# A change to a kernel

A Trainium2 kernel in raw Bass. Each change is traced through the code before it is run; then its result is given, and at the end why.

## The inputs

From the reference program:

~~~python
kernel_name = 'mk_seq_preln_d1_jaxref_r8_c4ad2c'
~~~

The reference program's inputs, by name, type and shape:

~~~text
L0_attn_x: float32 [8, 512, 128]
L0_attn_Wq: float32 [128, 16, 64]
L0_attn_bq: float32 [16, 64]
L0_attn_Wk: float32 [128, 16, 64]
L0_attn_bk: float32 [16, 64]
L0_attn_Wv: float32 [128, 16, 64]
L0_attn_bv: float32 [16, 64]
L0_attn_Wo: float32 [16, 64, 128]
L0_attn_bo: float32 [128]
L0_attn_gamma: float32 [128]
L0_attn_beta: float32 [128]
L0_ffn_router_w: float32 [64, 128]
L0_ffn_e_bias: float32 [64]
L0_ffn_Wg: float32 [64, 128, 64]
L0_ffn_Wu: float32 [64, 128, 64]
L0_ffn_Wd: float32 [64, 64, 128]
L0_ffn_SWg: float32 [128, 128]
L0_ffn_SWu: float32 [128, 128]
L0_ffn_SWd: float32 [128, 128]
~~~

## The kernel

This version passes the check below. Parts that the changes do not touch are left out, as marked.

~~~python
from contextlib import ExitStack
import concourse.bass as bass
from concourse import mybir
P = 128
F32 = mybir.dt.float32
F16 = mybir.dt.float16
BF16 = mybir.dt.bfloat16
ALU = mybir.AluOpType
ACT = mybir.ActivationFunctionType
AX = mybir.AxisListType
B, S, D = 8, 512, 128
H, K = 16, 64
HP = H // 2
PAIRS = B * HP
QT = S // P
TOK = B * S
NT = TOK // P
E, G, TOPG, TOPK = 64, 8, 4, 8
# ... lines 19 to 58 left out
def layer(nc, x, Wq, bq, Wk, bk, Wv, bv, Wo, bo, gamma, beta, router_w, e_bias,
          Wg, Wu, Wd, SWg, SWu, SWd, out):
    with ExitStack() as ctx:
        def sem(name):
            return ctx.enter_context(nc.semaphore(name))
# ... lines 64 to 66 left out
        def take(words, at=None):
            if at is None:
                at = top[0]
                top[0] += words
                assert top[0] <= ARENA, top[0]
            return arena[:, at:at + words]
        def f16(ap):
            return ap.bitcast(F16)
        xn = take(NT * D).rearrange("p (t d) -> p t d", t=NT)
        xT_hi_at, xT_lo_at = top[0], top[0] + TOK // 2
# ... lines 77 to 87 left out
        wq_hi, wq_lo, wk_hi, wk_lo, wv_hi, wv_lo = (
# ... lines 89 to 99 left out
        numlo_at = top[0]
# ... lines 101 to 111 left out
        raw_q, raw_k = (take(H * K, num_at + i * H * K) for i in range(2))
# ... lines 113 to 117 left out
        stat = take(8 * NT).rearrange("p (k t) -> p k t", k=8)
# ... lines 119 to 146 left out
        for ring in (fT_hi, fT_lo):
            ring.append(f16(take(S // 2)))
        top[0] = stack_at + 2 * 2 * 4 * S // 2
        coef_rows.append(take(S)[0:E, :])
        prod = take(2 * S).rearrange("p (r q) -> p r q", r=2)
        hid = take(6 * S, num_at).rearrange("p (r q) -> p r q", r=6)
        hid_hi, hid_lo = (f16(take(6 * S // 2)).rearrange("p (r q) -> p r q", r=6) for _ in range(2))
        ysb = take(S)
        assert top[0] <= stack_at + 4 * 2 * 4 * S // 2 + 2 * 4 * S // 2
        coef_hbm = [nc.dram_tensor(f"coef_rows{i}", (E, S), F32, kind="Internal").ap() for i in range(2)]
        bank = [ctx.enter_context(nc.psum_tensor(f"bank{i}", [P, 1024], F32)) for i in range(4)]
        ps8 = [bank[i // 2][:, (i % 2) * 512:(i % 2) * 512 + 512] for i in range(8)]
        ps_st = [ps8[0], ps8[1], ps8[2]]
        ps_ctx = ps8[3]
        ps_proj = ps8[6]
        ps_turn = ps8[7]
        ps_gate = [ps8[4], ps8[0], ps8[1]]
        ps_up = [ps8[5], ps8[2], ps8[6]]
        ps_down = ps8[3]
        in_x0 = sem("in_x0")
        in_x = sem("in_x")
        in_qk = sem("in_qk")
        in_vo = sem("in_vo")
        in_rest = sem("in_rest")
        w_in = [sem("w_in0"), sem("w_in1")]
        w_hi_done = sem("w_hi_done")
        w_split = sem("w_split")
        dve_step = sem("dve_step")
        act_step = sem("act_step")
        bv_spread = sem("bv_spread")
        a_norm = sem("a_norm")
        a_shift = sem("a_shift")
# ... lines 179 to 184 left out
        a_rstd = sem("a_rstd")
        qk_proj = sem("qk_proj")
        qk_hi = sem("qk_hi")
        qk_lo = sem("qk_lo")
# ... lines 189 to 193 left out
        max_done = sem("max_done")
# ... lines 195 to 245 left out
        def bank_c(m):
            return ps_turn
# ... lines 248 to 251 left out
        def work(m):
            return work_0 if m == 0 else work_n
        def x2(m):
            return xn[:, m * QT:(m + 1) * QT, :]
        def sfc(m):
            return tiles4(halves(xf)[0] if m == 0 else sfc_n)
# ... lines 258 to 268 stand in the diff
            for p, s in pieces:
                run(p, p % HP, p // HP, (s,))
        def wait(eng, s, value):
            if isinstance(value, int) and value <= 0:
                return
            eng.wait_ge(s, value)
        def upto(value, most):
            return min(value, most) if isinstance(value, int) else value
        def valid(pair, off=0):
            return not isinstance(pair, int) or 0 <= pair + off < PAIRS
        def steps(run, eng):
            for p in range(-3, FIRST):
                run(p, p % UNROLL, p // HP)
            with eng.Fori(0, (LOOP_END - FIRST) // UNROLL) as i:
                for u in range(UNROLL):
                    run(i * UNROLL + (FIRST + u), (FIRST + u) % UNROLL, i + (FIRST + u) // HP)
            for p in range(LOOP_END, PAIRS):
                run(p, p % UNROLL, p // HP)
        def batch_of(u, batch, off):
            return (u + off) % HP, batch + (u + off) // HP
        def blocks(eng, run):
            for n in range(B):
                run(n, n % 2, n == B - 1)
        block = ctx.enter_context(nc.Block())
        @block.sync
        def _(sp):
            xv = x.rearrange("b (t p) d -> p (b t) d", p=P)
            def vector(dst, src, done):
                with nc.allow_non_contiguous_dma(reason="small vectors"):
                    sp.dma_start(dst, src.rearrange("h k -> (h k)").rearrange("(n p) -> p n", p=P)).then_inc(done, 16)
            sp.dma_start(xn[:, 0:QT, :], xv[:, 0:QT, :]).then_inc(in_x0, 16)
            sp.dma_start(raw_q, Wq.rearrange("d h k -> d (h k)")).then_inc(in_qk, 16)
# ... lines 301 to 307 stand in the diff
                             Wo.rearrange("h k d -> (h k) d").rearrange("(n p) d -> p n d", p=P)).then_inc(in_vo, 16)
            def load_rest():
                vector(bv_c, bv, in_rest)
                for dst, src in ((gamma_b, gamma), (beta_b, beta), (bo_b, bo), (ebias_b, e_bias)):
                    sp.dma_start(dst, src.partition_broadcast(P)).then_inc(in_rest, 16)
# ... lines 313 to 318 stand in the diff
                return slice(n, n + 1) if isinstance(n, int) else bass.ds(n, 1)
            def load_x(m, r):
                sp.dma_start(xin[r], xb[rows(m)].rearrange("o p t d -> p (o t) d")).then_inc(x_in[r], 16)
            def turn(p, u):
                if valid(p, -2):
                    sp.wait_ge(ctx_lo, p - 2 + 1)
                    wait(sp, y_ps, p - 4 + 1)
                    for dst, src in ((ctxT_hi, ctx_h), (ctxT_lo, ctx_l)):
                        sp.dma_start_transpose(dst[:, u % 2, :].rearrange("p (t q) -> p t q", t=QT),
                                               src).then_inc(turned[u % 2], 16)
            def spread(r, k):
                for h in range(2):
                    sp.dma_start(coef_b[h * EXPERT:(h + 1) * EXPERT, (k - 1) % 4, :],
                                 coef_hbm[r][2 * k - 2 + h:2 * k - 1 + h, :].broadcast_to([EXPERT, S])
                                 ).then_inc(coef_in[(k - 1) % 4], 16)
            def run(p, u, batch):
                t = p + 3
                if p == ROUTE_0 - 1:
                    sp.wait_ge(scores_t, 8 * (p - 1))
                    load_x(0, 0)
                if valid(t):
                    wait(sp, scores_t, 8 * p)
                    r, z, odd = (u + 3) % 4, (u + 3) % 2, (u + 3) % 2
                    sp.wait_ge(qk_lo, 2 * t + 2)
                    for h in range(2):
                        a = flat[h * K:(h + 1) * K, z, :, :]
                        high, low = stack[0:K, r, h, :, :], stack[K:P, r, h, :, :]
                        if h == 0:
                            sp.dma_start(high[:, Q1:Q2 + 1, :], a[:, ZQH:ZQH + 1, :].broadcast_to([K, 2, S])).then_inc(stacked[odd], 16)
                            sp.dma_start(high[:, K1:K2 + 1, :], a[:, ZKH:ZKL + 1, :]).then_inc(stacked[odd], 16)
                            sp.dma_start(low[:, Q1:K1 + 1:2, :], a[:, ZQL:ZKH + 1:2, :]).then_inc(stacked[odd], 16)
# ... lines 350 to 359 stand in the diff
                    sp.wait_ge(scores_t, 8 * (PAIRS - 2))
                    sp.wait_ge(coef_out, 16)
                    for k in (1, 2):
                        spread(0, k)
                turn(p, u)
                w = p + 2
                if u % 2 == 0 and (not isinstance(w, int) or 0 <= w < PAIRS):
                    v, vb = batch_of(u, batch, 2)
                    tile, r = vb * (HP // 2) + v // 2 + 1, (v // 2 + 1) % 2
                    wait(sp, w_split, tile - 1)
                    j = tile - 1
                    e2 = slice(2 * j, 2 * j + 2) if isinstance(j, int) else bass.ds(j * 2, 2)
                    for n, src in enumerate((Wg, Wu)):
                        sp.dma_start(w_raw[:, r, n, :].rearrange("p (e i) -> p e i", e=2),
                                     src[e2].rearrange("e h i -> h e i")).then_inc(w_in[r], 16)
                    sp.dma_start(w_raw[:, r, 2, :], Wd[e2].rearrange("e i h -> (e i) h")).then_inc(w_in[r], 16)
            for p in range(-3, PAIRS):
                run(p, p % HP, p // HP)
            def send(n, r):
                sp.wait_ge(out_ready, n + 1)
                sp.dma_start(ov[rows(n)].rearrange("o p t d -> p (o t) d"), x2(n)).then_inc(out_sent, 16)
            def run_block(n, r, last):
                if n > 0:
                    sp.wait_ge(coef_sb, n + 1)
                    sp.dma_start(coef_hbm[r], coef_rows[r]).then_inc(coef_out, 16)
                    sp.wait_ge(coef_out, n * 16 + 16)
                for k in range(1 if n > 0 else 3, TILES):
                    if k > 4:
                        sp.wait_ge(prod_done, n * TILES + (k - 3))
                    elif n > 0:
                        sp.wait_ge(prod_done, n * TILES + (k - 4))
# ... lines 391 to 400 left out
            blocks(sp, run_block)
            send(B - 1, (B - 1) % 2)
            sp.wait_ge(out_sent, 16 * B)
        @block.gpsimd
        def _(pool):
# ... lines 406 to 410 left out
            pool.memset(v_hi[:, :, :, :, K:K + 1], 1.0).then_inc(pool_const, 1)
            pool.memset(half_pow, -0.5).then_inc(pool_const, 1)
            pool.memset(half_pow_a, -0.5).then_inc(pool_const, 1)
            pool.wait_ge(pool_const, 6)
            pool.memset(negmax, 0.0).then_inc(negmax_zero, 1)
            def deviations(tiles, counted):
# ... lines 417 to 423 stand in the diff
            def constants():
                pool.memset(post_eps, POST_EPS).then_inc(pool_const, 1)
                pool.memset(ln_eps, LN_EPS).then_inc(pool_const, 1)
                pool.memset(minus_one, -1.0).then_inc(pool_const, 1)
                pool.wait_ge(pool_const, 9)
            def route(m, r, k):
                if k in (3, 8):
                    done = m * 2 + (1 if k == 3 else 2)
                    pool.wait_ge(c_var, QT * done)
                    pool.tensor_tensor(veps, mean_var[:, :, 1], post_eps if k == 3 else ln_eps, ALU.add).then_inc(rstd_pow, 1)
                    pool.tensor_tensor(nmean, mean_var[:, :, 0], minus_one, ALU.mult).then_inc(rstd_pow, 1)
                    pool.wait_ge(rstd_pow, 3 * done - 1)
                    pool.tensor_tensor(rstd, veps, half_pow, ALU.pow).then_inc(rstd_pow, 1)
                    pool.wait_ge(rstd_pow, 3 * done)
                    pool.tensor_tensor(shift, nmean, rstd, ALU.mult).then_inc(rstd_done, 1)
                if k == 5:
                    pool.wait_ge(scaled, m + 1)
                    pool.tensor_tensor(ya, ya, gamma_b.unsqueeze(1).broadcast_to([P, QT, D]), ALU.mult).then_inc(gained, 1)
# ... lines 442 to 453 left out
            def run(p, u, batch):
                def lo(s):
                    for h in range(2):
                        pool.wait_ge(exp_done, 8 * p + 2 * s + h + 1)
                        if s == 0 and h == 0:
                            wait(pool, ctx_ps, 2 * (p - 2) + 2)
# ... lines 460 to 462 left out
                def split_weights():
                    v, vb = batch_of(u - u % 2, batch, 2)
                    tile, half = vb * (HP // 2) + v // 2, vb * (HP // 4) + v // 4
                    dst = slice(tile, tile + 1) if isinstance(tile, int) else bass.ds(tile, 1)
                    raw = w_raw[:, v // 2 % 2:v // 2 % 2 + 1, :, :]
                    if u % 2 == 0:
                        pool.wait_ge(w_in[v // 2 % 2], (half + 1) * 48)
                        pool.wait_ge(pool_const, 6)
                        pool.tensor_copy(w_hi[:, dst, :, :], raw).then_inc(w_hi_done, 1)
                    else:
                        pool.wait_ge(w_hi_done, tile + 1)
                        pool.wait_ge(pool_const, 6)
                        pool.tensor_tensor(w_lo[:, dst, :, :], raw, w_hi[:, dst, :, :],
                                           ALU.subtract).then_inc(w_split, 1)
                for s in range(4):
                    if valid(p) and not (isinstance(p, int) and p == PAIRS - 1):
# ... lines 479 to 484 stand in the diff
                    split_weights()
            steps(run, pool)
            def tile(t, r):
                pool.wait_ge(hid_hi_done, t + 1)
                wait(pool, down_done, t - 5)
                for q in range(2):
                    at = slice(q * S // 2, (q + 1) * S // 2)
                    last = pool.tensor_tensor(hid_lo[:, r, at], hid[:, r, at], hid_hi[:, r, at], ALU.subtract)
                last.then_inc(hid_lo_done, 1)
            def run_block(n, r, last):
                for k in range(1, TILES if last else TILES + 1):
                    if not last:
                        for part in (POOL_N if n else POOL_1).get(k, ()):
# ... lines 498 to 502 left out
        def _(act):
            n_act = [0]
            def step(ins):
                ins.then_inc(act_step, 1)
                n_act[0] += 1
            act.wait_ge(pool_const, 3)
            step(nc.scalar.activation(ident16, ident, ACT.Copy))
            for r in range(4):
                for h in range(2):
# ... lines 512 to 536 stand in the diff
                                                    bias=stat[:, 7, at:at + 1], scale=stat[:, 1, at:at + 1])
                    if t == QT - 1:
                        last.then_inc(a_norm, 1)
# ... lines 540 to 545 stand in the diff
                    for t in ((0, 1) if k == 4 else (2, 3)):
                        last = nc.scalar.activation(ya[:, t, :], ya[:, t, :], ACT.Identity,
                                                    bias=shift[:, t:t + 1], scale=rstd[:, t:t + 1])
                    if k == 5:
                        last.then_inc(scaled, 1)
                if k in (9, 10):
                    act.wait_ge(rstd_done, m * 2 + 2)
                    for t in ((0, 1) if k == 9 else (2, 3)):
                        last = nc.scalar.activation(xf[:, t, :], x2(m)[:, t, :], ACT.Identity,
                                                    bias=shift[:, t:t + 1], scale=rstd[:, t:t + 1])
                    if k == 10:
                        last.then_inc(xf_done, 1)
                if k == 11:
                    act.wait_ge(tr_c, m + 1)
                    nc.scalar.activation(fT_hi[r], bank_c(m), ACT.Copy).then_inc(tr_c_hi, 1)
                if k == 14:
                    act.wait_ge(logits, m + 1)
                    rows = bank_c(m)[:, 0:QT * E].rearrange("p (t e) -> p t e", t=QT)
                    if m == 0:
                        nc.scalar.activation(scores(m), rows, ACT.Exp, scale=-1.0).then_inc(logit_exp, 1)
                    else:
                        nc.scalar.activation(scores(m), rows, ACT.Sigmoid).then_inc(sigm, 1)
                if k == 30:
                    act.wait_ge(coef_t, m + 1)
                    wait(act, coef_out, (m - 1) * 16)
                    nc.scalar.activation(coef_rows[r], bank_c(m)[0:E, :], ACT.Copy).then_inc(coef_sb, 1)
            def run(p, u, batch, slots=range(4)):
                t = p + 3
                def hi(which, n):
                    act.wait_ge(qk_proj, 2 * t + which + 1)
# ... lines 576 to 580 left out
                def exponential(j):
                    if not valid(p):
                        return
                    if j == 0:
                        wait(act, ctx_ps, 2 * (p - 2) + 2)
                    act.wait_ge(scores_t, 8 * p + j + 1)
                    nc.scalar.activation(num[:, u % 2, j // 2, j % 2, :], ps_st[ST_BANK[j]], ACT.Exp).then_inc(exp_done, 1)
                for s in slots:
                    if s == 0:
                        if isinstance(p, int) and p == 1:
                            act.wait_ge(dve_step, A_DONE)
# ... lines 592 to 595 left out
                    if s == 1:
                        exponential(2)
                        if valid(p, 1):
                            act.wait_ge(max_done, 4 * (p + 1) + 4)
                            wait(act, maxrow_ps, p)
                            if isinstance(p, int) and p < 1:
                                act.wait_ge(negmax_zero, 1)
                            nc.scalar.activation(negmax[:, :, K:K + 2], rmax[:, (u + 1) % 2, :, :], ACT.Copy,
                                                 bias=EXP_SHIFT / ROW_SCALE, scale=-1.0 / ROW_SCALE).then_inc(negmax_done, 1)
# ... lines 605 to 607 left out
                    if s == 2:
                        if valid(p, 1):
                            act.wait_ge(maxrow_ps, p + 1 + 1)
                            nc.scalar.activation(stack[K:K + 2, (u + 1) % 4, :, Q2, :],
                                                 ps_turn[K:K + 2, :].unsqueeze(1).broadcast_to([2, 2, S]),
                                                 ACT.Copy).then_inc(maxrow, 1)
                        exponential(4)
                        if valid(p, -2):
                            act.wait_ge(ctx_done, 2 * (p - 2) + 2)
                            wait(act, turned[(u + 1) % 2], 32 * ((p - 3) // 2 + 1) if isinstance(p, int)
                                 else batch * (HP // 2 * 32) + 32 * ((u - 3) // 2 + 1))
                            nc.scalar.activation(ctx_h, ctxn[:, u % 2, :, :].rearrange("p t c -> p (t c)"),
                                                 ACT.Copy).then_inc(ctx_hi, 1)
                        exponential(5)
                    if s == 3:
                        exponential(6)
                        if valid(p):
                            act.wait_ge(v_proj, p + 1)
                            wait(act, ctx_ps, 2 * (p - 2) + 2)
                            nc.scalar.activation(v_hi[:, u % 2, :, :, 0:K],
                                                 ps_proj.rearrange("p (t h c) -> p t h c", t=QT, h=2),
                                                 ACT.Copy).then_inc(v_hi_done, 1)
# ... lines 630 to 638 left out
            def hid_hi_tile(t, r):
                act.wait_ge(hid_done, t + 1)
                wait(act, down_done, t - 5)
                nc.scalar.activation(hid_hi[:, r, :], hid[:, r, :], ACT.Copy).then_inc(hid_hi_done, 1)
            def take_sum(n):
                act.wait_ge(down_done, (n + 1) * TILES)
                nc.scalar.activation(ysb, ps_down, ACT.Copy).then_inc(y_copied, 1)
            def run_block(n, r, last):
                for k in range(1, TILES if last else TILES + 1):
# ... lines 648 to 651 left out
                    if isinstance(n, int) and n == 0:
                        tail(run, ACT_TAIL.get(k, ()))
                    if not last:
                        for part in (ACT_N if n else ACT_1).get(k, ()):
# ... lines 656 to 661 left out
            take_sum(B - 1)
        @block.vector
        def _(dve):
            n_step = [0]
            def step(ins):
                ins.then_inc(dve_step, 1)
                n_step[0] += 1
                dve.wait_ge(dve_step, n_step[0])
            def step_no_wait(ins):
                ins.then_inc(dve_step, 1)
                n_step[0] += 1
            stats_a = take(NT * 6, numlo_at).rearrange("p (t k) -> p t k", k=6)
            def statistics(t0, t1):
                for t in range(t0, t1):
                    step_no_wait(nc.vector.bn_stats(stats_a[:, t, :], xn[:, t, :]))
            def variance(t0, t1, expected):
                dve.wait_ge(dve_step, n_step[0])
                m0, m1, c0, c1 = (stats_a[:, t0:t1, i] for i in (1, 4, 2, 5))
                st = stat[:, :, t0:t1]
                step_no_wait(nc.vector.tensor_tensor(st[:, 2, :], m0, m1, ALU.add))
                step_no_wait(nc.vector.tensor_tensor(st[:, 3, :], m0, m1, ALU.subtract))
                step(nc.vector.tensor_tensor(st[:, 4, :], c0, c1, ALU.add))
                step_no_wait(nc.vector.tensor_scalar(st[:, 0, :], st[:, 2, :], 0.5, None, ALU.mult))
                step(nc.vector.scalar_tensor_tensor(out=st[:, 5, :], in0=st[:, 3, :], scalar=0.25,
                                                    in1=st[:, 3, :], op0=ALU.mult, op1=ALU.mult))
                step(nc.vector.scalar_tensor_tensor(out=st[:, 2, :], in0=st[:, 4, :], scalar=1.0 / D,
                                                    in1=st[:, 5, :], op0=ALU.mult, op1=ALU.add))
                step(nc.vector.tensor_scalar(st[:, 6, :], st[:, 2, :], LN_EPS, None, ALU.add))
                assert n_step[0] == expected, (n_step[0], expected)
            dve.wait_ge(in_x0, 16)
            statistics(0, QT)
            variance(0, QT, A_VAR0)
            dve.wait_ge(a_rstd, 1)
            for t in range(QT):
                step_no_wait(nc.vector.tensor_scalar(xn[:, t, :], xn[:, t, :], stat[:, 0, t:t + 1],
                                                     stat[:, 1, t:t + 1], ALU.subtract, ALU.mult))
# ... lines 698 to 731 stand in the diff
                if (p, s) == (0, 3):
# ... lines 733 to 742 stand in the diff
            def route(m, r, k, part=None):
                def own(ins):
                    ins.then_inc(route_step, 1)
                    n_route[0] += 1
                def settled():
                    dve.wait_ge(route_step, n_route[0])
# ... lines 749 to 753 left out
                tiles = slice(some[0], some[-1] + 1)
# ... lines 755 to 758 left out
                if k == 1:
                    if isinstance(m, int) and m == 0:
                        dve.wait_ge(scores_t, 8 * ROUTE_0)
                        dve.wait_ge(y_added, HP)
# ... lines 763 to 773 left out
                if k == 12:
                    dve.wait_ge(tr_c_hi, m + 1)
                    at = slice(some[0] * P, (some[-1] + 1) * P)
# ... lines 777 to 788 left out
                n4, n2, n1 = QT * G * 4, QT * G * 2, QT * G
# ... lines 790 to 852 left out
                if k == 28:
                    nc.vector.tensor_tensor(sfc(m), sfc(m), share.unsqueeze(2).broadcast_to([P, QT, E]), ALU.mult).then_inc(coef, 1)
            def run(p, u, batch, slots=range(4)):
                t = p + 3
                def row_max(pair, up, q):
                    if not valid(pair):
                        return
                    if q == 0:
                        wait(dve, negmax_done, pair - 1)
                    dve.wait_ge(max_scores, 4 * pair + q + 1)
                    nc.vector.tensor_reduce(rmax[:, up % 2, q, :], max_bank(pair, q).rearrange("p (h k) -> p h k", h=2),
                                            AX.X, ALU.max).then_inc(max_done, 1)
                def low(which):
                    if not valid(t):
                        return
                    n = batch_of(u, batch, 3)[0]
                    dve.wait_ge(qk_hi, 2 * t + which + 1)
                    nc.vector.scalar_tensor_tensor(out=flat[:, (u + 3) % 2, (ZQL, ZKL)[which], :], in0=proj_bank(t, which),
                                                   scalar=(bq8, bk_c)[which][:, n:n + 1],
                                                   in1=flat[:, (u + 3) % 2, (ZQH, ZKH)[which], :],
                                                   op0=ALU.add, op1=ALU.subtract).then_inc(qk_lo, 1)
                def normalise(h):
# ... lines 875 to 878 left out
                    if h == 0:
                        wait(dve, ctx_lo, p - 2)
                    dve.wait_ge(ctx_ps, 2 * (p - 1) + h + 1)
                    nc.vector.reciprocal(rden[:, h, :], c[:, :, K]).then_inc(rden_done, 1)
                    dve.wait_ge(rden_done, 2 * (p - 1) + h + 1)
                    nc.vector.tensor_tensor(ctxn[:, o, :, h * K:(h + 1) * K], c[:, :, 0:K],
                                            rden[:, h, :].unsqueeze(2).broadcast_to([P, QT, K]),
                                            ALU.mult).then_inc(ctx_done, 1)
                for s in slots:
                    if s == 0:
                        row_max(p + 1, u + 1, 2)
                        if isinstance(p, int) and p < 0:
                            row_max(p + 1, u + 1, 3)
                        if valid(p, -4):
                            _, b = batch_of(u, batch, -4)
                            dve.wait_ge(y_ps, p - 4 + 1)
                            wait(dve, y_added, p - 4)
                            dst = xn[:, bass.ds(b * QT, QT), :] if not isinstance(b, int) else xn[:, b * QT:b * QT + QT, :]
                            nc.vector.tensor_tensor(dst, ps_turn.rearrange("p (t d) -> p t d", t=QT), dst,
                                                    ALU.add).then_inc(y_added, 1)
                        for k, part in block_0_at(DVE_0, p, EARLY):
                            route(0, 0, k, part)
                        low(0)
                        if not isinstance(p, int) or p >= 0:
# ... lines 903 to 911 stand in the diff
                            nc.vector.tensor_tensor(ctx_l, ctxn[:, u % 2, :, :].rearrange("p t c -> p (t c)"),
                                                    ctx_h, ALU.subtract).then_inc(ctx_lo, 1)
                    if s == 3:
                        normalise(1)
                        if valid(p):
                            dve.wait_ge(v_hi_done, p + 1)
                            nc.vector.tensor_tensor(v_lo[:, u % 2, :, :, :],
                                                    ps_proj.rearrange("p (t h c) -> p t h c", t=QT, h=2),
                                                    v_hi[:, u % 2, :, :, 0:K], ALU.subtract).then_inc(v_lo_done, 1)
                    if isinstance(p, int) and p < FIRST:
                        rest_of_a(p, s)
                    if isinstance(p, int) and p == PAIRS - 1:
                        for h in range(2):
# ... lines 925 to 927 left out
                            nc.vector.tensor_tensor(num_lo[:, u % 2, s, h, :], num[:, u % 2, s, h, :],
                                                    num_hi[:, u % 2, s, h, :, 1], ALU.subtract).then_inc(lo_dve, 1)
# ... lines 930 to 932 left out
            def tile(n, r, k):
# ... lines 934 to 937 left out
                if k > 0:
                    j = k - 1
                    dve.wait_ge(coef_in[j % 4], n * (EP // 4 * 32) + (j // 4 + 1) * 32)
                    nc.vector.tensor_tensor(prod[:, i % 2, :], coef_b[:, j % 4, :], ps_up[i % 3],
                                            ALU.mult).then_inc(prod_done, 1)
# ... lines 943 to 946 left out
                wait(dve, hid_lo_done, t - 5)
                nc.vector.tensor_tensor(hid[:, i % 6, :], prod[:, i % 2, :], ps_gate[i % 3],
                                        ALU.mult).then_inc(hid_done, 1)
# ... lines 950 to 953 left out
            def run_block(n, r, last):
# ... lines 955 to 959 left out
                for k in range(1, TILES if last else TILES + 1):
# ... lines 961 to 967 left out
                    if not last:
                        for part in (DVE_N if n else DVE_1).get(k, ()):
# ... lines 970 to 973 left out
            add_sum(B - 1, (B - 1) % 2)
        @block.tensor
        def _(pe):
# ... lines 977 to 980 left out
                mm(out_, a_hi, b_lo, False, False)
                return mm(out_, a_lo, b_hi, False, stop)
            def transposes(n):
                wait(pe, a_norm, n)
                for t in range(QT):
# ... lines 986 to 996 stand in the diff
                        last = mm(ps8[3][:, 0:D], bv_rows[:, n, :], raw_o[:, n * D:(n + 1) * D], n == 0, n == HP - 1)
                    last.then_inc(bias_done, 1)
                if (p, s) in TURN_AT:
                    wait(pe, y_added, p - 3)
                    transposes(TURN_AT[p, s])
            pe.wait_ge(pool_const, 2)
            pe.wait_ge(dve_step, XN_READY)
            transposes(0)
            pe.wait_ge(dve_step, Q_READY)
            pe.wait_ge(tr_a_lo, 1)
            def tokens(pair, off=0, n=S):
                at = pair // HP * S + off
                return xT_hi[:, at:at + n], xT_lo[:, at:at + n]
# ... lines 1010 to 1034 left out
            def gate_up(n, r, k):
# ... lines 1036 to 1038 left out
                if isinstance(n, int) and n == 0 and k == TILES - 1:
                    pe.wait_ge(w_split, TILES)
                wait(pe, hid_done, t - 2)
                product(ps_gate[i % 3], w_hi[:, k, 0, :], w_lo[:, k, 0, :], fT_hi[r], fT_lo[r]).then_inc(g_ps, 1)
                wait(pe, prod_done, t - 2)
                product(ps_up[i % 3], w_hi[:, k, 1, :], w_lo[:, k, 1, :], fT_hi[r], fT_lo[r]).then_inc(u_ps, 1)
            def run(p, u, batch, slots=range(4)):
                t = p + 3
                def maxima(pair, up, q0):
                    if not valid(pair):
                        return
                    if q0 == 0:
                        half = (p + 2) // 2 if isinstance(p, int) else batch * (HP // 2) + (u + 2) // 2
# ... lines 1052 to 1058 stand in the diff
                                pe.wait_ge(max_done, 4 * pair + (1 if q0 else 0))
                        else:
                            pe.wait_ge(max_done, 4 * pair + q0)
                        for h in range(2):
                            st = stack[h * K:(h + 1) * K, up % 4, h, :, :]
                            last = mm(max_bank(pair, q)[:, h * S:(h + 1) * S], st[:, Q1, q * P:(q + 1) * P], st[:, K1, :], True, True)
                        last.then_inc(max_scores, 1)
                def scores(j):
                    if not valid(p):
                        return
                    if j == 0:
                        pe.wait_ge(maxrow, p + 1)
                        wait(pe, exp_done, 8 * p)
                    elif j in (1, 2):
                        if valid(p, 1):
                            pe.wait_ge(max_done, 4 * (p + 1) + 3)
                        else:
                            pe.wait_ge(exp_done, 8 * p + j - 3)
                    elif j in (5, 6):
                        if valid(p, 2):
                            pe.wait_ge(max_done, 4 * (p + 2) + 1)
# ... lines 1080 to 1083 left out
                    ks, h = slice(j // 2 * P, (j // 2 + 1) * P), j % 2
                    o = ps_st[ST_BANK[j]]
                    st = stack[:, u % 4, h, :, :]
                    mm(o, st[:, K1, ks], st[:, Q1, :], True, False)
                    mm(o, st[0:K + 2, K2, ks], st[0:K + 2, Q2, :], False, True).then_inc(scores_t, 1)
                def project(which):
                    if not valid(t):
                        return
                    n, _ = batch_of(u, batch, 3)
# ... lines 1093 to 1103 stand in the diff
                    if not valid(p, -1):
                        return
                    h, q0, o = s // 2, 2 * (s % 2), (u + 1) % 2
                    if q0 == 0:
                        wait(pe, ctx_done, 2 * (p - 1) + h)
                    if s == 0:
                        pe.wait_ge(v_lo_done, p)
                    if p == 1 and s == 0:
                        pe.wait_ge(dve_step, A_DONE)
                    for k in range(QT):
# ... lines 1114 to 1118 left out
                        for q in (q0, q0 + 1):
                            qs = slice(q * P, (q + 1) * P)
# ... lines 1121 to 1126 left out
                for s in slots:
# ... lines 1128 to 1138 left out
                    if s == 2:
                        maxima(p + 2, u + 2, 0)
                        if valid(p, 1):
                            wait(pe, y_added, p - 4 + 1)
                            pe.wait_ge(negmax_done, p + 1 + 1)
                            if (p, 0) in TURN_AT:
                                pe.wait_ge(tr_a_lo, TURN_AT[p, 0] + 1)
# ... lines 1146 to 1155 left out
                    if s == 3:
                        scores(6)
                        if valid(p):
                            n, _ = batch_of(u, batch, 0)
                            if p == 0:
                                pe.wait_ge(dve_step, V_READY)
                            pe.wait_ge(qk_lo, upto(2 * t + 2, 2 * PAIRS))
# ... lines 1163 to 1168 left out
                        if valid(p, -3):
                            n, _ = batch_of(u, batch, -3)
                            wait(pe, y_added, p - 4 + 1)
# ... lines 1172 to 1184 left out
                    if (p, s) == (PAIRS - 1, 1):
                        pe.wait_ge(w_split, 1)
                        pe.wait_ge(max_done, 4 * PAIRS)
# ... lines 1188 to 1190 left out
            def down(n, r, k):
# ... lines 1192 to 1195 left out
                if k == 0:
                    wait(pe, y_copied, n)
# ... lines 1198 to 1206 left out
            def run_block(n, r, last):
                for k in range(1, TILES if last else TILES + 1):
# ... lines 1209 to 1211 left out
                    if isinstance(n, int) and n == 0:
                        tail(run, PE_TAIL.get(k, ()))
                    if not last:
                        for part in (PE_N if n else PE_1).get(k, ()):
# ... lines 1216 to 1219 left out
            for k in range(1, 5):
                if k == 2:
                    pe.wait_ge(v_lo_done, PAIRS)
                gate_up(0, 0, k)
                tail(run, PE_TAIL_UP.get(k, ()))
            pe.wait_ge(ctx_done, 2 * PAIRS)
            down(0, 0, 0)
            blocks(pe, run_block)
A_VAR0 = QT + 7
# ... lines 1229 to 1244 stand in the diff
    import numpy as np
    import concourse.bacc as bacc
    from concourse.bass_utils import run_bass_kernel_spmd
    nc = bacc.Bacc("TRN2", target_bir_lowering=False, num_devices=1)
    arrays, args = {}, []
    for name in ["L0_attn_" + n for n in _INS] + ["L0_ffn_" + n for n in _FFN]:
# ... lines 1251 to 1253 left out
    out = nc.dram_tensor("out_0", (B, S, D), F32, kind="ExternalOutput").ap()
# ... lines 1255 to 1257 left out
~~~

## The check

Each version is built for the chip and then run in the instruction-level simulator with its race detector on. The run must end, and the outputs must be finite and agree with the reference within bounds. A version can fail by a data race, a semaphore race, a deadlock, NaN or inf, wrong values, a read of memory that it has not written, or a refusal by the build. The simulator fills memory that was never written with NaN and refuses most reads of bytes that still belong to an earlier tile.

## Change 1, to the kernel above

~~~diff
--- before.py
+++ after.py
@@ -258,11 +258,9 @@
         def scores(m):
             return tiles4(halves(xin[0])[0] if m == 0 else scores_n)
         def max_bank(pair, q):
-            if isinstance(pair, int) and pair == 0:
-                return (bank[0], bank[2], bank[1], bank[0])[q]
             return (bank[0], bank[2])[q % 2]
         def proj_bank(t, which):
-            return ps8[1] if isinstance(t, int) and (t, which) == (0, 1) else ps_proj
+            return {(0, 1): ps8[1], (1, 0): ps_turn, (1, 1): ps8[2]}.get((t, which), ps_proj) if isinstance(t, int) else ps_proj
         def block_0_at(parts, p, s):
             return parts.get((p, s), ()) if isinstance(p, int) else ()
         def tail(run, pieces):
@@ -301,7 +299,8 @@
             sp.dma_start(raw_k, Wk.rearrange("d h k -> d (h k)")).then_inc(in_qk, 16)
             vector(bq8, bq, in_qk)
             vector(bk_c, bk, in_qk)
-            sp.dma_start(xn[:, QT:, :], xv[:, QT:, :]).then_inc(in_x, 16)
+            def load_later_x(t0, t1):
+                sp.dma_start(xn[:, t0:t1, :], xv[:, t0:t1, :]).then_inc(in_x, 16)
             def load_vo():
                 sp.dma_start(raw_v, Wv.rearrange("d h k -> d (h k)")).then_inc(in_vo, 16)
                 sp.dma_start(raw_o.rearrange("p (n c) -> p n c", n=HP),
@@ -313,6 +312,8 @@
                 sp.dma_start(router_raw[0:E, :], router_w).then_inc(in_rest, 16)
                 for n, src in enumerate((SWg, SWu, SWd)):
                     sp.dma_start(w_raw[:, 0, n, :], src).then_inc(w_in[0], 16)
+            load_vo()
+            load_rest()
             xb = x.rearrange("b (t p) d -> b p t d", p=P)
             ov = out.rearrange("b (t p) d -> b p t d", p=P)
             def rows(n):
@@ -350,10 +351,10 @@
                         else:
                             sp.dma_start(high, a).then_inc(stacked[odd], 16)
                             sp.dma_start(low[:, Q1:K1 + 1:2, :], a[:, ZQH:ZKH + 1, :]).then_inc(stacked[odd], 16)
-                if p == -3:
-                    load_vo()
                 if p == -2:
-                    load_rest()
+                    load_later_x(QT, NT // 2)
+                if p == -1:
+                    load_later_x(NT // 2, NT)
                 if p == PAIRS - 1:
                     sp.wait_ge(coef_sb, 1)
                     sp.dma_start(coef_hbm[0], coef_rows[0]).then_inc(coef_out, 16)
@@ -417,7 +418,6 @@
                 pool.wait_ge(dve_step, counted)
                 pool.tensor_tensor(stat[:, 1, tiles], stat[:, 6, tiles], half_pow_a[:, tiles], ALU.pow).then_inc(a_rstd, 1)
             deviations(slice(0, QT), A_VAR0)
-            deviations(slice(QT, NT), A_VAR1)
             pool.wait_ge(in_rest, 6 * 16)
             for n in range(HP):
                 pool.tensor_copy(bv_rows[:, n, :], bv_c[:, n:n + 1].broadcast_to([P, P])).then_inc(bv_spread, 1)
@@ -479,6 +479,9 @@
                         lo(s)
                     if isinstance(p, int) and (p, s) == (ROUTE_0, 1):
                         constants()
+                    if s == 1 and isinstance(p, int) and (p + 1, 0) in TURN_AT:
+                        n = TURN_AT[p + 1, 0]
+                        deviations(slice(n * QT, (n + 1) * QT), A_VAR1)
                     for k in block_0_at(POOL_0, p, s):
                         route(0, 0, k)
                 if not isinstance(p, int) or -2 <= p - u % 2 < PAIRS:
@@ -512,25 +515,28 @@
                     step(nc.scalar.activation(stack[K:K + 2, r, h, K2, :], row_scale[K:K + 2, :], ACT.Copy,
                                               scale=ident[K:K + 2, K + h:K + h + 1]))
             act.wait_ge(in_qk, 4 * 16)
-            step(nc.scalar.activation(wq_hi, raw_q.rearrange("p (n c) -> p n c", n=HP), ACT.Copy, scale=K ** -0.5))
-            step(nc.scalar.activation(wk_hi, raw_k.rearrange("p (n c) -> p n c", n=HP), ACT.Copy))
+            def weights_qk_hi(n0, n1):
+                for dst, raw, scale in ((wq_hi, raw_q, K ** -0.5), (wk_hi, raw_k, 1.0)):
+                    step(nc.scalar.activation(dst[:, n0:n1, :], raw.rearrange("p (n c) -> p n c", n=HP)[:, n0:n1, :],
+                                              ACT.Copy, scale=scale))
+            weights_qk_hi(0, 2)
             assert n_act[0] == ACT_QK
             def hi_block(n):
                 act.wait_ge(tr_a, n + 1)
                 nc.scalar.activation(xT_hi[:, n * S:(n + 1) * S], ps_turn if n else ps8[0], ACT.Copy).then_inc(tr_a_hi, 1)
             def rest_of_a(p, s):
-                if (p, s) == (-1, 1):
+                if (p, s) == (-2, 1):
                     act.wait_ge(in_vo, 2 * 16)
                     step(nc.scalar.activation(wv_hi, raw_v.rearrange("p (n c) -> p n c", n=HP), ACT.Copy))
                     step(nc.scalar.activation(wo_hi, raw_o.rearrange("p (n c) -> p n c", n=HP), ACT.Copy))
                     assert n_act[0] == ACT_VO
-                if (p, s) == (0, 1):
+                if (p, s) == (-1, 0):
                     act.wait_ge(router_t, 1)
                     step(nc.scalar.activation(router_hi, ps8[3][:, 0:E], ACT.Copy))
                     assert n_act[0] == ACT_REST
                 if (p, s) in NORM_AT:
-                    act.wait_ge(a_shift, 1)
                     n, tiles = NORM_AT[p, s]
+                    act.wait_ge(a_shift, n)
                     for t in tiles:
                         at = n * QT + t
                         last = nc.scalar.activation(xn[:, at, :], xn[:, at, :], ACT.Identity,
@@ -540,6 +546,8 @@
                 if (p, s) in TURN_AT:
                     hi_block(TURN_AT[p, s])
             hi_block(0)
+            weights_qk_hi(2, HP)
+            assert n_act[0] == ACT_QK_ALL
             def route(m, r, k):
                 if k in (4, 5):
                     act.wait_ge(rstd_done, m * 2 + 1)
@@ -698,34 +706,39 @@
             assert n_step[0] == XN_READY, n_step[0]
             dve.wait_ge(in_qk, 4 * 16)
             step_no_wait(nc.vector.tensor_scalar(bq8, bq8, K ** -0.5, None, ALU.mult))
-            def weights_lo(dst, hi_, raw, scale=1.0):
+            def weights_lo(dst, hi_, raw, scale=1.0, n0=0, n1=HP):
                 step_no_wait(nc.vector.scalar_tensor_tensor(
-                    out=dst, in0=raw.rearrange("p (n c) -> p n c", n=HP), scalar=scale, in1=hi_,
-                    op0=ALU.mult, op1=ALU.subtract))
+                    out=dst[:, n0:n1, :], in0=raw.rearrange("p (n c) -> p n c", n=HP)[:, n0:n1, :], scalar=scale,
+                    in1=hi_[:, n0:n1, :], op0=ALU.mult, op1=ALU.subtract))
             def lo_block(n):
                 dve.wait_ge(tr_a_hi, n + 1)
                 nc.vector.tensor_tensor(xT_lo[:, n * S:(n + 1) * S], ps_turn if n else ps8[0], xT_hi[:, n * S:(n + 1) * S],
                                         ALU.subtract).then_inc(tr_a_lo, 1)
             dve.wait_ge(act_step, ACT_QK - 1)
-            weights_lo(wq_lo, wq_hi, raw_q, K ** -0.5)
+            weights_lo(wq_lo, wq_hi, raw_q, K ** -0.5, 0, 2)
             assert n_step[0] == Q_READY, n_step[0]
+            dve.wait_ge(act_step, ACT_QK)
+            weights_lo(wk_lo, wk_hi, raw_k, 1.0, 0, 2)
+            assert n_step[0] == QK_READY, n_step[0]
             lo_block(0)
-            dve.wait_ge(act_step, ACT_QK)
-            weights_lo(wk_lo, wk_hi, raw_k)
-            assert n_step[0] == QK_READY, n_step[0]
+            dve.wait_ge(act_step, ACT_QK_ALL - 1)
+            weights_lo(wq_lo, wq_hi, raw_q, K ** -0.5, 2, HP)
+            dve.wait_ge(act_step, ACT_QK_ALL)
+            weights_lo(wk_lo, wk_hi, raw_k, 1.0, 2, HP)
+            assert n_step[0] == W_READY, n_step[0]
             def rest_of_a(p, s):
                 if (p, s) in STATS_AT:
-                    dve.wait_ge(in_x, 16)
+                    dve.wait_ge(in_x, 16 if STATS_AT[p, s][1] <= NT // 2 else 2 * 16)
                     statistics(*STATS_AT[p, s])
+                if (p, s) == (2, 2):
+                    variance(QT, NT, A_VAR1)
                 if (p, s) == (-2, 1):
-                    variance(QT, NT, A_VAR1)
-                if (p, s) == (-1, 2):
-                    dve.wait_ge(act_step, ACT_VO)
+                    dve.wait_ge(act_step, ACT_VO - 1)
                     weights_lo(wv_lo, wv_hi, raw_v)
                     assert n_step[0] == V_READY, n_step[0]
-                if (p, s) == (-1, 3):
+                    dve.wait_ge(act_step, ACT_VO)
                     weights_lo(wo_lo, wo_hi, raw_o)
-                if (p, s) == (0, 2):
+                if (p, s) == (-1, 2):
                     dve.wait_ge(act_step, ACT_REST)
                     step_no_wait(nc.vector.tensor_tensor(router_lo, ps8[3][:, 0:E], router_hi, ALU.subtract))
                     assert n_step[0] == ROUTER_READY, n_step[0]
@@ -733,10 +746,12 @@
                     dve.wait_ge(bias_done, 1)
                     step_no_wait(nc.vector.tensor_tensor(attn_bias, ps8[3][:, 0:D], bo_b, ALU.add))
                     assert n_step[0] == A_DONE, n_step[0]
-                if (p, s) == (0, 3):
-                    dve.wait_ge(a_rstd, 2)
-                    nc.vector.scalar_tensor_tensor(out=stat[:, 7, QT:], in0=stat[:, 0, QT:], scalar=-1.0,
-                                                   in1=stat[:, 1, QT:], op0=ALU.mult, op1=ALU.mult).then_inc(a_shift, 1)
+                if s == 2 and (p + 1, 0) in TURN_AT:
+                    n = TURN_AT[p + 1, 0]
+                    at = slice(n * QT, (n + 1) * QT)
+                    dve.wait_ge(a_rstd, n + 1)
+                    nc.vector.scalar_tensor_tensor(out=stat[:, 7, at], in0=stat[:, 0, at], scalar=-1.0,
+                                                   in1=stat[:, 1, at], op0=ALU.mult, op1=ALU.mult).then_inc(a_shift, 1)
                 if (p, s) in TURN_AT:
                     lo_block(TURN_AT[p, s])
             n_route = [0]
@@ -903,9 +918,12 @@
                             row_max(p + 1, u + 1, 3)
                     if s == 1:
                         normalise(0)
+                        if isinstance(p, int) and p == -2:
+                            low(1)
                     if s == 2:
                         row_max(p + 2, u + 2, 0)
-                        low(1)
+                        if not isinstance(p, int) or p != -2:
+                            low(1)
                         row_max(p + 2, u + 2, 1)
                         if valid(p, -2):
                             dve.wait_ge(ctx_hi, p - 2 + 1)
@@ -986,11 +1004,10 @@
                     last = nc.tensor.transpose((ps_turn if n else ps8[0])[:, t * P:(t + 1) * P], xn[:, n * QT + t, :], ident)
                 last.then_inc(tr_a, 1)
             def rest_of_a(p, s):
-                if (p, s) == (0, 1):
+                if (p, s) == (-2, 3):
                     pe.wait_ge(in_rest, 6 * 16)
-                    pe.wait_ge(max_done, 3)
                     nc.tensor.transpose(ps8[3][:, 0:E], router_raw[0:E, :], ident[0:E, 0:E]).then_inc(router_t, 1)
-                if (p, s) == (0, 3):
+                if (p, s) == (-1, 3):
                     pe.wait_ge(dve_step, ROUTER_READY)
                     pe.wait_ge(bv_spread, HP)
                     for n in range(HP):
@@ -1052,7 +1069,7 @@
                         pe.wait_ge(stacked[up % 2], 80 * (half + 1))
                     for q in (q0, q0 + 1):
                         if pair == 0:
-                            wait(pe, max_done, q - 2)
+                            wait(pe, max_done, q - 1)
                         elif q == q0:
                             wait(pe, exp_done, 8 * p - 1 if q0 else 8 * p + 3)
                             if p <= 0:
@@ -1093,11 +1110,14 @@
                     wh, wl = ((wq_hi, wq_lo), (wk_hi, wk_lo))[which]
                     if which == 0:
                         wait(pe, v_lo_done, p)
-                        if not valid(p, -1):
-                            wait(pe, qk_lo, 2 * t)
+                        if t == 2:
+                            pe.wait_ge(qk_lo, 1)
+                            pe.wait_ge(dve_step, W_READY)
+                        elif t > 2 and not valid(p, -1):
+                            pe.wait_ge(qk_lo, 2 * t)
                     elif t == 0:
                         pe.wait_ge(dve_step, QK_READY)
-                    else:
+                    elif t > 1:
                         pe.wait_ge(qk_lo, 2 * t + 1)
                     product(proj_bank(t, which), wh[:, n, :], wl[:, n, :], *tokens(t)).then_inc(qk_proj, 1)
                 def context(s):
@@ -1229,16 +1249,18 @@
 XN_READY = A_VAR0 + QT
 Q_READY = XN_READY + 2
 QK_READY = XN_READY + 3
-A_VAR1 = QK_READY + NT - QT + 7
-V_READY = A_VAR1 + 1
-ROUTER_READY = A_VAR1 + 3
-A_DONE = A_VAR1 + 4
+W_READY = XN_READY + 5
+V_READY = W_READY + 1
+ROUTER_READY = W_READY + 3
+A_DONE = ROUTER_READY + 12 + 1
+A_VAR1 = A_DONE + 16 + 7
 ACT_QK = 1 + 8 + 2
-ACT_VO = ACT_QK + 2
-ACT_REST = ACT_QK + 3
-STATS_AT = {(-3, 2): (QT, 14), (-3, 3): (14, 20), (-2, 0): (20, 26), (-2, 1): (26, NT)}
-TURN_AT = {(n + n // 2 + 1, 0): n for n in range(1, B)}
-NORM_AT = {(n + n // 2, 3): (n, range(QT)) for n in range(1, B)}
+ACT_QK_ALL = ACT_QK + 2
+ACT_VO = ACT_QK_ALL + 2
+ACT_REST = ACT_VO + 1
+STATS_AT = {(0, 0): (QT, 10), (0, 2): (10, 16), (1, 0): (16, 22), (1, 2): (22, 27), (2, 0): (27, NT)}
+TURN_AT = {(4, 0): 1, (5, 0): 2, (6, 0): 3, (7, 0): 4, (9, 0): 5, (10, 0): 6, (11, 0): 7}
+NORM_AT = {(p - 1, 3): (n, range(QT)) for (p, _), n in TURN_AT.items()}
 _INS = ["x", "Wq", "bq", "Wk", "bk", "Wv", "bv", "Wo", "bo", "gamma", "beta"]
 _FFN = ["router_w", "e_bias", "Wg", "Wu", "Wd", "SWg", "SWu", "SWd"]
 def kernel(**inputs):
~~~

### Trace

1. The diff, in order.
 - `max_bank`: pair 0 loses its own banks. `proj_bank`: pair 1 gets `ps_turn` and `ps8[2]`.
 - sync: `load_vo` and `load_rest` are issued at once. The later x is split in two DMAs (p=-2: tiles 4..15; p=-1: tiles 16..31), both on `in_x`.
 - gpsimd: `deviations` becomes per block, at (p,1) before a turn.
 - scalar: Q/K high weights are split 0..1 and 2..7; VO moves to (-2,1), the router to (-1,0), and `a_shift` is counted.
 - vector: low weights are split; statistics move to p=0..2 and the variance to (2,2); the shift is per block; `low(1)` is earlier at p=-2.
 - tensor: the router transpose moves to (-2,3) and the bias to (-1,3); the router transpose's `max_done` wait is dropped, pair 0's maxima now wait for `max_done, q - 1`, and `qk_lo` waits are relaxed.
 - New step constants and tables.

2. PSUM for pair 0 maxima. With `(bank[0], bank[2])[q % 2]`, q=0 and q=1 use fresh banks and q=2 reuses bank[0]. Its wait is now `max_done, q - 1` = 1, so the q=0 reduction is finished; q=3 waits for 2. Bank[0] also holds `ps8[0]` (turn of block 0) and `ps8[1]` (projection (0,1)). The maxima wait on `stacked[0]`, whose DMAs follow `sp.wait_ge(qk_lo, 2 * t + 2)` = 2, and `qk_lo`=2 comes after `lo_block(0)` and `low(1)` on the vector queue. The reuse is ordered.

3. Projection banks. (0,0) is `ps_proj`, (0,1) `ps8[1]`, (1,0) `ps_turn`, (1,1) `ps8[2]`: four distinct 2 KiB banks, so pair 1 needs no wait. (2,0) returns to `ps_proj` after `pe.wait_ge(qk_lo, 1)`, the reader of (0,0). (2,1) waits for `qk_lo` 5, the reader of (2,0). (3,0) waits for 6. Weights: n=0,1 are covered by `Q_READY` (the query weights of n=0) and `QK_READY`, n from 2 by `W_READY` at t=2. The router's `ps8[3]` is the second half of bank[1], which pair 0's maxima no longer use, so dropping `max_done, 3` costs nothing.

4. Step counts on the vector engine. bq8 and wq_lo give XN_READY+2, wk_lo +3, the second halves +5 = W_READY. wv_lo makes W_READY+1 = V_READY, wo_lo +2, router_lo +3 = ROUTER_READY. Then statistics (0,0) tiles 4..9 and (0,2) tiles 10..15 add 12, and `attn_bias` at (0,3) adds 1: A_DONE. (1,0), (1,2), (2,0) add 6+5+5 = 16 and the variance 7: A_VAR1. Every assert agrees. Scalar counts: 11, then 13, 15, 16, matching ACT_QK to ACT_REST.

5. Does anything wait on itself? The pool at (3,1) waits for A_VAR1, reached by vector at (2,2). Vector at (3,2) waits for `a_rstd` 2, scalar at (3,3) for `a_shift` 1, tensor at (4,0) for `a_norm` 1. Blocks 2..7 follow the same chain at later p. Block 1 tokens are first projected at t=8, p=5, after the turn at p=4. No cycle appears in the printed lines.

6. The split load on `in_x`. Nothing printed on sync makes the p=-1 load wait for the p=-2 load to land; `qk_lo` 6 and the like concern other data. Vector waits `in_x` 16 at (0,0) for tiles 4..9 while the second load may be in flight. The Trainium skill's DMA page warns that two in-flight DMAs sharing a semaphore can satisfy a wait for 16 with a mixture of increments, and that completion is not FIFO per issuing engine. So the value 16 does not identify the first load. That is a real semaphore fault on the chip; whether whole-DMA increments from one queue are told apart by the detector is not settled by these lines.

7. Where do the moved statistics live? `stats_a = take(NT * 6, numlo_at)`: 192 fp32 words from `numlo_at`, reserved by explicit address and thus sharing storage with whatever else starts there. The line `numlo_at = top[0]` is followed by omitted lines; the name and the parallel `raw_q, raw_k ... num_at` say the owner is `num_lo`. That placement itself is not printed.

8. Lifetimes under that owner. Before the change, bn_stats ended at (-2,1), with the variance directly after, ahead of any attention numerator; the first `num_lo` write comes only with pair 0. Now statistics write words 24..59 at (0,0), 60..95 at (0,2), and so on to word 191 at (2,0), and the variance reads 24..191 at (2,2).

9. Who else writes there during p=0..2? The pool's `lo(s)` runs for valid p and waits on `pool.wait_ge(exp_done, 8 * p + 2 * s + h + 1)`, then (for s=0, h=0) on `ctx_ps`. Its store is omitted, but the last-pair version on vector shows the form: `num_lo[:, u % 2, s, h, :]`, a subtraction of `num_hi` from `num`. At p=0, u=0, s=0, h=0 the slot is the first 512 16-bit elements, 256 words, which covers all 192 words of `stats_a`. At p=2 the same slot is written again.

10. Is there an order? `exp_done` comes from the scalar engine, which waits on `scores_t`, not on the statistics. The vector `bn_stats` waits only on `in_x`. The scalar wait for A_DONE at p=1 comes after pair 0 has started its exponentials, and A_DONE precedes the statistics of p=1 and p=2 anyway. Conversely, tensor reads the low numerators of pair 0 during p=1, while vector writes statistics at (1,0) and (1,2) with no wait on those reads. Neither direction is closed by a printed line.

11. Other moved reads: `raw_o` for the bias and the router data are covered by `in_rest` 96 and by ACT_VO through the vector's ROUTER_READY. `bv_rows` has `bv_spread`. The shift slices read `stat` rows 0 and 1 after A_VAR1 and `a_rstd`.

12. Weighing. The banks, counts and chain of waits hold. Two faults remain: the statistics scratch overlapping the live low numerators, written by vector and pool without order on every schedule if `num_lo` sits at `numlo_at`; and the ambiguous `in_x` count, met slightly earlier but dependent on how DMA increments are modelled. The scratch overlap is ranked first, so the forecast is a data race in SBUF, with a semaphore race as the alternative.

Verdict before the run: it fails with a data race (chance of passing: 14 in 100).

### Result

The version failed with a semaphore race.

~~~text
SemaphoreRace: DVE (I-8169) waits for semaphore $101 in_x >= 16, which can be met by SP (I-80) (incremented it to 16) and also by SP (I-90) (incremented it to 32): on hardware the wait may pass after either.
~~~

## Trying a fix

Step 6 found it: `load_later_x` raises `in_x` to 16 as I-80 and to 32 as I-90, so DVE I-8169 cannot attribute 16. Sync must await the first load before issuing the second. The scratch overlap of steps 7 to 10, likely hidden behind this stop, is mended too.

~~~diff
--- before.py
+++ after.py
@@ -355,4 +355,5 @@
                     load_later_x(QT, NT // 2)
                 if p == -1:
+                    sp.wait_ge(in_x, 16)
                     load_later_x(NT // 2, NT)
                 if p == PAIRS - 1:
@@ -679,5 +680,5 @@
                 ins.then_inc(dve_step, 1)
                 n_step[0] += 1
-            stats_a = take(NT * 6, numlo_at).rearrange("p (t k) -> p t k", k=6)
+            stats_a = fT_hi[0].bitcast(F32)[:, 0:NT * 6].rearrange("p (t k) -> p t k", k=6)
             def statistics(t0, t1):
                 for t in range(t0, t1):
~~~

The second load's increments now follow the sync wait for 16, so they cannot stand in for the first load's. The 192 statistics words fit the 256 words of `fT_hi[0]`, first filled by route part 11, long after (2,2). The risk is that left-out lines give that tile's storage another early owner, or that a further fault was hidden. Sync waits only for a plain load, so no cycle arises, and passing is more likely than not. Chance of passing: 70 in 100.

The patched version passed the check.

The run confirms both hunks together, in the simulator and not on a chip. The sync wait cures the race, since the second load's increments now follow the first's, but it gives up the overlap of the two loads and holds sync's later DMAs; one semaphore per load would do neither. The `stats_a` move was not tested alone, so the overlap stays unproven, and the move rests on left-out lines, which hold the placement of `fT_hi[0]` and the slot of route part 11.

## Why change 1 failed

Before the change `in_x` counted one DMA, so only its full increment could meet the wait. The Trainium skill's DMA page gives the rule: a DMA's engines finish independently, and two DMAs in flight on one semaphore can fill a count between them. On a chip `bn_stats` could read tiles 4 to 15 before they land. The waits for both loads' total are sound.

The trace in hindsight. Step 6 traced the right pair and the right wait, then set it aside with "whether whole-DMA increments from one queue are told apart by the detector is not settled". The check's own list names a semaphore race apart from a data race, and one printed `in_x` for two unordered loads fits it.

Step 12 ranked the `stats_a` overlap first as occurring "on every schedule" although it was conditional ("if `num_lo` sits at `numlo_at`"). It also admitted that the `in_x` wait is met earlier: it stands before the first `statistics` call of p=0.

No message names that overlap. Step 10 is also wrong about (1,2): at (1,1) the vector queue has already passed `dve.wait_ge(ctx_ps, 2 * (p - 1) + h + 1)` in `normalise(0)`, a wait for 1, which follows the head-0 context of pair 0, the reader of that slot. Of the two writes in p=1, only the one at (1,0) lacks a printed wait on those reads. The counts in steps 2 to 5 and the 192 words hold.

To carry over. When a change splits one DMA into several on the same semaphore, check each wait below the final total: unless the later DMA is ordered after that wait, or after the increments that it counts, the loads need separate semaphores or the wait must be raised to their total.
